# A change to a kernel

A Trainium2 kernel in raw Bass. Each change is traced through the code before it is run; then its result is given, and at the end why.

## The inputs

The reference program's inputs, by name, type and shape:

~~~text
x: float32 [4, 512, 256]
ctx_1024: float32 [4, 512, 256]
L0_ffn_kernel: bfloat16 [256, 256]
L0_ffn_input_scale: float32 [1]
L0_ffn_kernel_scale: float32 [1]
L0_ffn_bias: bfloat16 [256]
L1_xattn_Wq: float32 [256, 256]
L1_xattn_Wkv: float32 [512, 256]
L1_xattn_Wproj: float32 [256, 256]
L1_xattn_bproj: float32 [256]
L1_ffn_router_weight: float32 [8, 256]
L1_ffn_router_bias: float32 [8]
L1_ffn_gate_up_proj: float32 [8, 1024, 256]
L1_ffn_gate_up_proj_bias: float32 [8, 1024]
L1_ffn_down_proj: float32 [8, 256, 512]
L1_ffn_down_proj_bias: float32 [8, 256]
~~~

## The kernel

This version passes the check below. Parts that the changes do not touch are left out, as marked.

~~~python
from contextlib import ExitStack
import concourse.bass as bass
import math
import numpy as np
from concourse import mybir
F32, F16, BF16, I32 = mybir.dt.float32, mybir.dt.float16, mybir.dt.bfloat16, mybir.dt.int32
ALU, ACT, AX = mybir.AluOpType, mybir.ActivationFunctionType, mybir.AxisListType
P = 128
B, S, D = 4, 512, 256
H, HD = 16, 16
T = S // P
KD = D // P
NT = B * T
E, I = 8, 512
# ... lines 15 to 18 left out
QUADS = H // 4
# ... lines 20 to 39 left out
FIRST = NT - T
# ... lines 41 to 46 left out
def tables():
    pos = np.arange(S, dtype=np.float64)
    base = (np.arange(0, HD, 2) + 0.4 * HD) / (1.4 * HD)
    scale = base[None, :] ** (pos / 512.0)[:, None]
# ... lines 51 to 79 left out
    numbers = dict(low_no=np.tile((np.arange(P) - MIDDLE)[None, :, None], (P, 1, FIRST)),
# ... lines 81 to 84 left out
    out["before"] = np.tile((np.arange(E)[None, :] < np.arange(E)[:, None]).astype(np.float32)[None], (P, 1, 1))
# ... lines 86 to 95 left out
def list_parts(raw, raw_next):
    n_no = sum(math.prod(shape) for _, shape in LIST_NO)
    parts = dict(numbers=raw[:, 0:n_no // 2].bitcast(F16))
# ... lines 99 to 110 left out
def choose_experts(dve, done, logit, before, tmp, chosen):
    above, equal, rank, top, expo = tmp
# ... lines 113 to 119 left out
    done(dve.tensor_scalar(chosen.rearrange("p e t -> p t e"), rank[:], TOPK - 0.5, None, ALU.is_lt))
    done(dve.tensor_reduce(top[:], logit, AX.X, ALU.max))
    done(dve.tensor_tensor(expo[:], logit, top[:, :, None].to_broadcast([P, T, E]), ALU.subtract))
def weigh_experts(dve, done, tmp, chosen, combine):
    expo, total = tmp[4], tmp[3]
    done(dve.tensor_tensor(expo[:], expo[:], chosen.rearrange("p e t -> p t e"), ALU.mult))
    done(dve.tensor_reduce(total[:], expo[:], AX.X, ALU.add))
    done(dve.reciprocal(total[:], total[:]))
    done(dve.tensor_tensor(expo[:], expo[:], total[:, :, None].to_broadcast([P, T, E]), ALU.mult))
    done(dve.tensor_scalar(combine, expo[:], 1 / (WS * WS), None, ALU.mult))
def xattn_ffn_moe_kernel(nc, t, out):
# ... lines 131 to 133 left out
    max_d = dram("max_d", (QUADS, 8, S), F16)
    x_d = dram("x_d", (NT, P, D), F32)
    xr_d = dram("xr_d", (NT * P, XW), F32)
    with ExitStack() as both:
# ... lines 138 to 141 left out
        chosen, combine = keep("chosen", [P, E, NT + 1], F16), keep("combine", [P, NT, E])
        base, zero16 = keep("base", [P, E]), keep("zero16", [P, P], F16)
        consts = keep("consts", [P, sum(math.prod(shape) for _, shape in ROUTE_CONSTS)])
        above, equal = (keep(name, [P, T, E * E], F16)[:] for name in ("above", "equal"))
        tmp = above, equal, keep("rank", [P, T, E]), keep("top", [P, T]), keep("expo", [P, T, E])
        routing = logit, chosen, combine, consts, tmp, base, zero16
# ... lines 148 to 153 left out
def early_buffers(sb):
    pair = lambda name, *a: [sb(f"{name}{i}", *a) for i in range(2)]
    return dict(
# ... lines 157 to 173 left out
def phase_a(nc, t, out, stack0_d, stack1_d, max_d, x_d, xr_d, raw, raw_next, w, bias16, routing, ident16, prep):
    with ExitStack() as ctx:
# ... lines 176 to 185 left out
        logit, chosen, combine, consts, tmp, base, zero16 = routing
        route_const = route_parts(consts)
        lists = list_parts(raw, raw_next)
# ... lines 189 to 192 left out
        wp = sb("wp", [P, QUADS, D])
# ... lines 194 to 208 left out
        o_raw, o_t = sb("o_raw", [P, 2, S]), sb("o_t", [P, QUADS, S])
# ... lines 210 to 214 left out
        sc = ctx.enter_context(nc.psum_tensor("sc", [P, 2, 512], F32))
# ... lines 216 to 241 left out
        r_out, r_take, r_back, r_add = (sem(f"r_{n}") for n in ("out", "take", "back", "add"))
# ... lines 243 to 249 left out
        st1_in = [sem(f"st1_in{i}") for i in range(QUADS)]
# ... lines 251 to 254 left out
        m_in = [sem(f"m_in{i}") for i in range(QUADS)]
# ... lines 256 to 260 left out
        den_mm, den_rec, den_spread, den_turn = (sem(f"den_{n}") for n in ("mm", "rec", "spread", "turn"))
        o_norm = sem("o_norm")
        x_bias = sem("x_bias")
        pr_mm, pr_x = sem("pr_mm"), sem("pr_x")
# ... lines 265 to 270 left out
        list_in, list_pre, list_step, list_low, list_mm, list_took = (sem(f"list_{n}") for n in ("in", "pre", "step", "low", "mm", "took"))
        choose_step, rt_exp, weigh_step, share_out = sem("choose_step"), sem("rt_exp"), sem("weigh_step"), sem("share_out")
        flat = lambda ap: ap.rearrange("p t d -> p (t d)")
        heads = lambda ap: ap[:].rearrange("p c (h d) -> p c h d", d=HD)
        LAST = B - 1
        SLOTS = 2 * H
        halves, quads, chunks = range(2), range(QUADS), [(half, c) for half in range(2) for c in range(T)]
        twos = [(half, cc) for half in range(2) for cc in range(2)]
        tiles = [(q, pair, qt) for q in quads for pair in range(2) for qt in range(T)]
        pieces = [(e, i) for e in range(EARLY_E) for i in range(WP)]
        ARGS = {}
        ARGS |= {name: TURN0 for name in ("turn0", "turn0_high", "turn0_low", "turn0_store")}
        ARGS |= {name: halves for name in ("normalise_a", "o_part", "o_rest", "root_a", "rows_high", "rows_low", "stats_a",
                                        "copy_q", "linear", "linear_add", "linear_scale", "o_add", "o_proj",
                                        "stack0", "state", "state_low", "state_sum", "turn3", "turn3_take", "turn4",
                                        "turn4_take", "turn_q", "v", "v_take")}
# ... lines 287 to 292 stand in the diff
        ARGS |= {name: range(SLOTS) for name in ("exp", "score")}
        ARGS |= {name: pieces for name in ("w_high", "w_low")}
        ARGS |= {name: chunks for name in ("r_mask", "r_scores")}
        ARGS |= {name: tiles for name in ("max_reduce", "maxima")}
        ARGS |= {name: range(SLOTS // 2) for name in ("values",)}
        def all_steps():
            placed = [(place, (name, b, arg)) for name, batches in ORDER.items() for b, places in enumerate(batches)
                      for place, arg in zip(places, ARGS.get(name, (0,)))]
            return [step for _, step in sorted(placed, key=lambda s: s[0])]
        BANKS = {"turn0": ("misc", 1), "state": ("misc", 1), "r_outs": ("misc", 1), "r_back": ("misc", 1), "turn_q": ("misc", 1),
                 "linear": ("misc", 1), "turn3": ("misc", 1), "qk": ("misc", 1), "v": ("misc", 1),
                 "den": ("misc", 1), "den_turn": ("misc", 1), "o_proj": ("misc", 1), "o_part": ("misc", 1), "turn4": ("misc", 1), "route": ("misc", 1),
                 "r_scores": ("sc", 2), "maxima": ("sc", 2), "max_turn": ("sc", 1)}
        READ_IN = {"turn0": ("turn0_high", "turn0_low"), "state": ("state_sum",), "r_outs": ("r_take",), "r_back": ("r_add",),
                   "turn_q": ("copy_q",), "linear": ("linear_scale",), "turn3": ("turn3_take",),
                   "qk": ("qk_high", "qk_low"), "v": ("v_take",), "den": ("den_rec",), "den_turn": ("o_norm",),
                   "o_proj": ("o_add",), "turn4": ("turn4_take",), "route": ("route_take",), "r_scores": ("r_mask",),
                   "maxima": ("max_reduce",), "max_turn": ("max_copy",),
                   "o_part": ("o_add",)}
        bank_no = {}
        def last_quad(b, q):
            return (b, q) == (LAST, QUADS - 1)
        def in_ring(step):
            name, b, arg = step
            return name in BANKS and not (name in ("den", "den_turn") and last_quad(b, arg))
        def bank(name, arg, i=0):
            pair, n = bank_no[name, arg]
            return (misc if pair == "misc" else sc)[:, (n + i) % 2, :]
# ... lines 321 to 350 left out
        def _(sp):
# ... lines 352 to 373 left out
            const(wp[:], t["wp_quads"].rearrange("(k p) d -> p k d", k=QUADS))
# ... lines 375 to 384 left out
            assert n_const[0] == N_CONST
# ... lines 386 to 406 left out
            def qk_store(b, n):
                if n == 0:
                    for q in range(QUADS):
# ... lines 410 to 413 left out
            def stack1(b, q):
                sp.wait_ge(st1_out[q // 2], (b + 1) * 4 * 16)
                need(sp, s_mm, b * 64 - 48 + q * 16)
                for w in range(2):
                    for par in range(2):
                        dst = (sq1 if w == 0 else kz1)[par * ROW:par * ROW + KR, q // 2, q % 2 * 2:q % 2 * 2 + 2]
                        sp.dma_start(dst, heads_of(stack1_d, w, q, QUADS, par)).then_inc(st1_in[q], 16)
            def max_store(b, q):
                sp.wait_ge(m_cp, b * QUADS + q + 1)
                need(sp, m_in[q], b * 32)
                sp.dma_start(max_d[q], max_t[:]).then_inc(m_out, 16)
                sp.wait_ge(m_out, (b * QUADS + q + 1) * 16)
# ... lines 426 to 429 left out
            def next_ctx(b, _):
# ... lines 431 to 433 left out
                if b < LAST:
                    load_ctx(b + 1)
            def next_ctx_t(b, _):
                if b < LAST:
# ... lines 438 to 453 left out
            def out_store(b, _):
                sp.wait_ge(pr_x, (b + 1) * 2)
# ... lines 456 to 468 left out
            def share_store(b, _):
                sp.wait_ge(weigh_step, (b + 1) * WEIGH_STEPS)
                sp.dma_start(xr_d.rearrange("(b t p) d -> b p t d", b=B, t=T)[b][:, :, D:],
                             combine[:, b * T:(b + 1) * T, :]).then_inc(share_out, 16)
            def list_load(b, _):
                sp.wait_ge(w_lo, EARLY_E * WP)
                sp.dma_start(lists["numbers"], t["list_no"]).then_inc(list_in, 16)
            run({"list_load": list_load, "share_store": share_store, "turn0_store": turn0_store, "stack0": stack0, "qk_store": qk_store, "stack1": stack1, "max_store": max_store,
                 "next_ctx": next_ctx, "next_ctx_t": next_ctx_t, "next_x": next_x, "x_back": x_back_, "out_store": out_store, "w_load": w_load})
            sp.wait_ge(share_out, LAST * 16)
            sp.wait_ge(x_out, B * 2 * 16)
        @block.gpsimd
        def _(pool):
# ... lines 482 to 486 left out
            pool.memset(chosen[:], 0.0).then_inc(chosen_zero, 1)
# ... lines 488 to 507 left out
            def den_spread_(b, q):
                n = b * QUADS + q
                pool.wait_ge(den_rec, n + 1)
                need(pool, den_turn, n)
# ... lines 512 to 521 left out
        def _(act):
# ... lines 523 to 549 left out
            def turn0_high(b, arg):
# ... lines 551 to 556 left out
                act.activation(t0[w][0][:, half, :], bank("turn0", arg), ACT.Copy).then_inc(t0_hi, 1)
# ... lines 558 to 563 left out
            def r_take_(b, arg):
# ... lines 565 to 568 left out
                act.activation(o_r[:, n % 2, :], bank("r_outs", arg), ACT.Copy).then_inc(r_take, 1)
            def linear_scale(b, u):
# ... lines 571 to 573 left out
                act.activation(y_a[:].rearrange("p t d -> p (t d)"), bank("linear", u), ACT.Copy,
                               scale=s_both[:, 0:1]).then_inc(ffn_y, 1)
            def turn3_take(b, k):
                act.wait_ge(tr3, b * 2 + k + 1)
                need(act, qk_mm, b * 4)
                act.activation(x3[:, k, :], bank("turn3", k), ACT.Copy).then_inc(t3_ok, 1)
            def qk_high(b, n):
                act.wait_ge(qk_mm, b * 4 + n + 1)
                need(act, st1_out[n % 2], (b * 4 + 2 * (n // 2)) * 16)
                act.activation(t1[0][:, n % 2, :], bank("qk", n), ACT.Copy).then_inc(qk_hi, 1)
            def v_take(b, u):
                act.wait_ge(v_mm, b * 2 + u + 1)
                need(act, pv_mm, (b - 1) * SLOTS // 2)
                act.activation(v1[b % 2][:, 2 * u:2 * u + 2, :, 0:HD],
                               bank("v", u).rearrange("p (t h d) -> p t h d", t=2, h=H),
# ... lines 589 to 596 left out
            def o_take_(b, q):
                act.wait_ge(pv_mm, b * SLOTS // 2 + 4 * (q + 1))
                need(act, o_norm, b * QUADS + q - 1)
                act.activation(o_raw[:, q % 2, :], pv[:, q % 2, :], ACT.Copy).then_inc(o_take, 1)
            def turn4_take(b, u):
                act.wait_ge(tr4, b * 2 + u + 1)
                need(act, rt_mm, b)
                act.activation(x4[:, u].rearrange("p k h n -> p (k h n)"), bank("turn4", u).bitcast(F16), ACT.Copy).then_inc(t4_ok, 1)
# ... lines 605 to 610 left out
            def route_exp(b, _):
                act.wait_ge(choose_step, (b + 1) * CHOOSE_STEPS)
                act.activation(tmp[4][:], tmp[4][:], ACT.Exp).then_inc(rt_exp, 1)
# ... lines 614 to 617 left out
        def _(dve):
            def steps(sem_):
                count = [0]
                def done(ins):
                    count[0] += 1
                    ins.then_inc(sem_, 1)
                    dve.wait_ge(sem_, count[0])
                return done, count
# ... lines 626 to 636 left out
            def quantise_weights(b, _):
# ... lines 638 to 641 left out
                done, count = steps(w8_step)
# ... lines 643 to 651 left out
                assert count[0] == W8_STEPS
# ... lines 653 to 693 left out
            def turn0_low(b, arg):
                half, w = arg
                dve.wait_ge(t0_hi, b * 4 + TURN0.index(arg) + 1)
                dve.tensor_tensor(t0[w][1][:, half, :], bank("turn0", arg), t0[w][0][:, half, :],
                                  ALU.subtract).then_inc(t0_lo, 1)
            def state_sum(b, half):
# ... lines 700 to 703 left out
                u = bank("state", half).rearrange("p (c n) -> p c n", c=T)
# ... lines 705 to 714 left out
            def r_mask_(b, arg):
                half, c = arg
                for g in range(2):
# ... lines 718 to 721 left out
                    dve.tensor_tensor(rm[:, m % RM], bank("r_scores", arg, g).rearrange("p (h n) -> p h n", h=4),
                                      causal[:, None, :].to_broadcast([P, 4, P]), ALU.mult).then_inc(r_mask, 1)
            def r_add_(b, arg):
# ... lines 725 to 727 left out
                back = bank("r_back", arg).rearrange("p (t h d) -> p t h d", t=2, d=2 * HD)[:, :, :, 0:HD]
                dve.tensor_tensor(xs, back, xs, ALU.add).then_inc(r_add, 1)
            def quantise(b, i):
                count = [(0, 3, 5)[i]]
                def done(ins):
                    count[0] += 1
                    ins.then_inc(quant, 1)
                    dve.wait_ge(quant, b * QUANT_STEPS + count[0])
# ... lines 736 to 746 left out
                if i == 2:
# ... lines 748 to 750 left out
                    assert count[0] == QUANT_STEPS
            def copy_q(b, k):
                dve.wait_ge(xq_tr, b * 2 + k + 1)
                need(dve, ffn_mm, b * 2)
                dve.tensor_copy(xq_t[:, k, :], bank("turn_q", k)[:, 0:256].bitcast(BF16)).then_inc(xq_cp, 1)
# ... lines 756 to 764 left out
            def qk_low(b, n):
                dve.wait_ge(qk_hi, b * 4 + n + 1)
                dve.tensor_tensor(t1[1][:, n % 2, :], bank("qk", n), t1[0][:, n % 2, :],
# ... lines 768 to 774 left out
            def max_split(b, q):
                n = b * QUADS + q
# ... lines 777 to 782 left out
            def max_copy(b, q):
                n = b * QUADS + q
                dve.wait_ge(m_tr, n + 1)
                need(dve, m_out, n * 16)
                dve.tensor_copy(max_t[:], bank("max_turn", q)[0:8, 0:256].bitcast(F16)).then_inc(m_cp, 1)
            def den_rec_(b, q):
                n = b * QUADS + q
                dve.wait_ge(den_mm, n + 1)
                need(dve, den_spread, n)
                dve.reciprocal(rden[:], (sc[:, 0, :] if last_quad(b, q) else bank("den", q))[:, 0:T * 4]).then_inc(den_rec, 1)
            def o_norm_(b, q):
                dve.wait_ge(den_turn, b * QUADS + q + 1)
                need(dve, pr_mm, b * 2)
                dve.tensor_tensor(o_t[:, q, :], sc[:, 0, :] if last_quad(b, q) else bank("den_turn", q), o_raw[:, q % 2, :], ALU.mult).then_inc(o_norm, 1)
# ... lines 797 to 799 left out
            def o_add(b, u):
# ... lines 801 to 803 left out
                dve.tensor_tensor(xs, bank("o_part" if b == LAST else "o_proj", u), xs, ALU.add).then_inc(pr_x, 1)
            def stats_a(b, u):
                j, n, two = OUT_LN, 2 * b + u, slice(2 * u, 2 * u + 2)
                dve.wait_ge(pr_x, n + 1)
# ... lines 808 to 823 left out
            def route_take(b, _):
                dve.wait_ge(rt_mm, b + 1)
                dve.scalar_tensor_tensor(logit[:, b * T:(b + 1) * T, :], bank("route", 0)[:, 0:T * E].rearrange("p (t e) -> p t e", t=T),
# ... lines 827 to 833 left out
            def counted(sem_, at):
                count = [at]
                def done(ins):
                    count[0] += 1
                    ins.then_inc(sem_, 1)
                    dve.wait_ge(sem_, count[0])
                return done, count
            def list_place(b, _):
                done, _ = counted(list_step, 0)
                pre = sc[:, 1, 0:E * (FIRST + 1)].rearrange("p (e t) -> p e t", e=E)
                dve.wait_ge(list_pre, 1)
                done(dve.tensor_copy(base[:], pre[:, :, FIRST]))
                done(dve.scalar_tensor_tensor(lists["unchosen"], chosen[:, :, 0:FIRST], -1.0,
                                              route_const["behind"][:, None, 0:FIRST].to_broadcast([P, E, FIRST]), ALU.add, ALU.mult))
                done(dve.scalar_tensor_tensor(lists["place"], pre[:, :, 0:FIRST], -MIDDLE, lists["unchosen"], ALU.add, ALU.add))
                done(dve.tensor_scalar(lists["high"], lists["place"], 1 / P, ROUND, ALU.mult, ALU.add))
                done(dve.tensor_scalar(lists["high16"], lists["high"], ROUND, None, ALU.subtract))
                done(dve.scalar_tensor_tensor(lists["low16"], lists["high16"], -float(P), lists["place"], ALU.mult, ALU.add))
            def list_high(b, _):
# ... lines 853 to 855 left out
                done(dve.tensor_tensor(lists["high_token"], lists["high_no"], over(lists["high16"].rearrange("p e t -> p (e t)")), ALU.is_equal))
                done(dve.tensor_tensor(lists["high_token"], lists["high_token"], over(lists["token"]), ALU.mult))
            def list_low_(b, e):
                need(dve, list_mm, e - LOW_HOT + 1)
                dve.tensor_tensor(lists["low_hot"][:, e % LOW_HOT], lists["low_no"],
                                  lists["low16"][:, e, None, :].to_broadcast([P, P, FIRST]), ALU.is_equal).then_inc(list_low, 1)
            def list_take(b, _):
                dve.wait_ge(list_mm, E)
                dve.tensor_copy(lists["rows_first"], sc[:, 1, 256:256 + E * HI]).then_inc(list_took, 1)
            def choose(b, _):
                dve.wait_ge(rt_ok, b + 1)
                dve.wait_ge(chosen_zero, 1)
                need(dve, weigh_step, b * WEIGH_STEPS)
                done, count = counted(choose_step, b * CHOOSE_STEPS)
                tiles_ = slice(b * T, (b + 1) * T)
                choose_experts(dve, done, logit[:, tiles_, :], route_const["before"], tmp, chosen[:, :, tiles_])
                assert count[0] == (b + 1) * CHOOSE_STEPS
            def weigh(b, _):
                dve.wait_ge(rt_exp, b + 1)
                done, count = counted(weigh_step, b * WEIGH_STEPS)
                tiles_ = slice(b * T, (b + 1) * T)
                weigh_experts(dve, done, tmp, chosen[:, :, tiles_], combine[:, tiles_, :])
                assert count[0] == (b + 1) * WEIGH_STEPS
            run({"list_place": list_place, "list_high": list_high, "list_low": list_low_, "list_take": list_take,
# ... lines 880 to 887 left out
        def _(pe):
# ... lines 889 to 894 left out
            def take(name, arg, read_by, i=0):
                last = read[bank_no[name, arg][0]]
                if last[0] is not None:
                    pe.wait_ge(*last[0])
                last[:] = [last[1], read_by]
                return bank(name, arg, i)
            rounds = {"st": True, "sc": 0, "open": None}
            def stay_awake(n):
                if not (rounds["st"] or rounds["sc"]):
                    return
                if rounds["sc"]:
                    pe.wait_ge(m_cp, B * QUADS)
                to = st[:, 0, :] if rounds["st"] else sc[:, 0, :]
                for _ in range(n):
                    pe.matmul(to, ident16[:], ident16[:, None, :].to_broadcast([P, S // P, P]), start=True, stop=True)
# ... lines 910 to 913 left out
            def turn0(b, arg):
                half, w = arg
                to = take("turn0", arg, (t0_lo, b * 4 + TURN0.index(arg) + 1))
                pe.wait_ge(rot_q if w == 0 else rot_k, (b + 1) * 2)
                turn(to, q_r if w == 0 else k_r, half).then_inc(tr0, 1)
            def state_(b, half):
                to = take("state", half, (state_ok, (b * 2 + half) * 5 + 5))
# ... lines 921 to 926 left out
            def r_scores(b, arg):
# ... lines 928 to 932 left out
                to = [take("r_scores", arg, (r_mask, n + par + 1), par) for par in range(2)]
# ... lines 934 to 940 left out
                if b < 2:
                    stay_awake(AWAKE["r_scores"])
            def r_outs(b, arg):
                half, cc = arg
                to = take("r_outs", arg, (r_take, b * 4 + half * 2 + cc + 1))
# ... lines 946 to 962 left out
            def r_back_(b, arg):
                half, cc = arg
                n = b * 4 + half * 2 + cc
                to = take("r_back", arg, (r_add, n + 1))
# ... lines 967 to 970 left out
            def turn_q(b, k):
                to = take("turn_q", k, (xq_cp, b * 2 + k + 1))
# ... lines 973 to 976 left out
            def linear(b, u):
                to = take("linear", u, (ffn_y, b * 2 + u + 1))
# ... lines 979 to 985 left out
            def turn3(b, k):
                if b == 0 and k == 0:
                    stay_awake(AWAKE["turn3"])
                to = take("turn3", k, (t3_ok, b * 2 + k + 1))
                pe.wait_ge(ln_out[2], b + 1)
                turn(to, x_n, k).then_inc(tr3, 1)
            def qk(b, n):
                w, m = 1 - n // 2, n % 2
                to = take("qk", n, (qk_lo, b * 4 + n + 1))
# ... lines 995 to 1002 left out
            def v(b, u):
                to = take("v", u, (v_ok, b * 2 + u + 1))
# ... lines 1005 to 1013 left out
            def maxima(b, arg):
# ... lines 1015 to 1018 left out
                for par in range(2):
                    rows = slice(par * ROW, par * ROW + KR)
                    to = take("maxima", arg, (m_max, n), par)
# ... lines 1022 to 1024 left out
            def max_turn(b, q):
                n = b * QUADS + q
                to = take("max_turn", q, (m_cp, n + 1))
# ... lines 1028 to 1032 left out
                if n == B * QUADS - 1:
# ... lines 1034 to 1037 left out
            def score(b, slot):
# ... lines 1039 to 1052 left out
                else:
                    stay_awake(AWAKE["score"])
                if rounds["sc"] > 1:
                    stay_awake(AWAKE["score"])
                    rounds["sc"] -= 1
            def values(b, n):
# ... lines 1059 to 1061 left out
                if kt == 0:
                    need(pe, o_take, b * QUADS + q - 1)
# ... lines 1064 to 1072 left out
            def den(b, q):
                if not last_quad(b, q):
                    stay_awake(AWAKE["den"])
                to = sc[:, 0, :] if last_quad(b, q) else take("den", q, (den_rec, b * QUADS + q + 1))
                pe.wait_ge(o_take, b * QUADS + q + 1)
                for qt in range(T):
                    ins = pe.matmul(to[:, 4 * qt:4 * qt + 4], o_raw[:, q % 2, qt * P:(qt + 1) * P], pick[:],
                                    start=True, stop=True)
                ins.then_inc(den_mm, 1)
            def den_turn_(b, q):
                if not last_quad(b, q):
                    stay_awake(AWAKE["den_turn"])
                to = sc[:, 0, :] if last_quad(b, q) else take("den_turn", q, (o_norm, b * QUADS + q + 1))
                pe.wait_ge(den_spread, b * QUADS + q + 1)
# ... lines 1087 to 1094 stand in the diff
                                        stop=(q == QUADS - 1), skip_group_check=True)
                return ins
            def o_proj(b, u):
                to = take("o_proj", u, (pr_x, b * 2 + u + 1))
# ... lines 1099 to 1107 stand in the diff
            def turn4(b, u):
                if u == 0:
                    stay_awake(AWAKE["turn4"])
                to = take("turn4", u, (t4_ok, b * 2 + u + 1)).bitcast(F16)
                pe.wait_ge(row_lo, b * 2 + u + 1)
                for k in range(KD):
                    for hl in range(2):
                        for i in range(2):
                            at = (2 * k + hl) * 2 * P + i * P
                            ins = pe.transpose(to[:, at:at + P], x_rows[:, 2 * u + i, hl, k * P:(k + 1) * P], ident16[:])
                ins.then_inc(tr4, 1)
            def route(b, _):
                stay_awake(AWAKE["route"])
                to = take("route", 0, (rt_ok, b + 1))
# ... lines 1122 to 1128 left out
            def list_pre_(b, _):
                pe.wait_ge(m_cp, B * QUADS)
                pe.wait_ge(list_in, 16)
                pe.wait_ge(choose_step, LAST * CHOOSE_STEPS)
                pre = sc[:, 1, 0:E * (FIRST + 1)].rearrange("p (e t) -> p e t", e=E)
                pe.matmul(pre, lists["lower"], chosen[:, :, 0:FIRST + 1], start=True, stop=False, skip_group_check=True)
                for i in range(FIRST):
                    ins = pe.matmul(pre[:, :, i + 1:], lists["ones"], chosen[:, :, i:i + 1].to_broadcast([P, E, FIRST - i]),
                                    start=False, stop=(i == FIRST - 1), skip_group_check=True)
                ins.then_inc(list_pre, 1)
            def list_rows(b, e):
                pe.wait_ge(list_low, e + 1)
                for i in range(FIRST):
                    ins = pe.matmul(sc[:, 1, 256 + e * HI:256 + (e + 1) * HI], lists["low_hot"][:, e % LOW_HOT, :, i],
                                    lists["high_token"][:, :, e * FIRST + i], start=(i == 0), stop=(i == FIRST - 1))
                ins.then_inc(list_mm, 1)
            run({"list_pre": list_pre_, "list_rows": list_rows, "quantise_weights": quantise_weights,
# ... lines 1146 to 1152 stand in the diff
W8_STEPS = 10
QUANT_STEPS = 7
CHOOSE_STEPS, WEIGH_STEPS = 7, 5
def phase_m(nc, t, out, xr_d, w, raw, raw_next, bias16, routing, ident16):
    with ExitStack() as ctx:
        def sb(name, shape, dt=F32):
            return ctx.enter_context(nc.sbuf_tensor(name, shape, dt))
        def sem(name):
# ... lines 1161 to 1167 stand in the diff
        lists = list_parts(raw, raw_next)
        high_hot, high_token = (sb(name, [P, HI, E * T], F16) for name in ("high_hot", "high_token"))
        bias_d, counts = sb("bias_d", [P, E, D]), sb("counts", [P, E])
        unchosen, place, high = (sb(name, [P, E, T]) for name in ("unchosen", "place", "high"))
        high16, low16 = (sb(name, [P, E, T], F16) for name in ("high16", "low16"))
        low_hot = sb("low_hot", [P, E, P, T], F16)
        more, blocks, ends = sb("more", [P, E, E]), sb("blocks", [P, E]), sb("ends", [P, E])
        past, spent, hot = sb("past", [P, NB, E]), sb("spent", [P, NB, E]), sb("hot", [P, NB, E])
        expert, first, column = sb("expert", [P, NB]), sb("first", [P, NB]), sb("column", [P, NB])
        table = sb("table", [P, 2, NB], I32)
        rows = sb("rows", [P, SPARE + 2 * E], I32)
        block_rows, share = sb("block_rows", [P, NB, 2], I32), sb("share", [P, NB, 2])
        share_of, bias_of = sb("share_of", [P, 2, E]), sb("bias_of", [P, 8, E])
# ... lines 1181 to 1189 left out
        tr_ps = ctx.enter_context(nc.psum_tensor("tr_ps", [P, 2, 512], F32))
        bias_in, share_out = sem("bias_in"), sem("m_share_out")
        rt, rt_exp = sem("rt"), sem("m_rt_exp")
        pre_mm = sem("pre_mm")
        low_ok, rows_mm = sem("low_ok"), sem("rows_mm")
        bias_ok, table_ok, rows_ok = sem("bias_ok"), sem("table_ok"), sem("rows_ok")
        list_ok = sem("list_ok")
        g_in = [sem(f"g_in{i}") for i in range(GX)]
        share_of_ok, share_ok = sem("share_of_ok"), sem("share_ok")
        bias_of_ok, bias_put = sem("bias_of_ok"), sem("bias_put")
        x_tr, xt_ok = sem("x_tr"), sem("xt_ok")
        gate_mm, up_mm = sem("gate_mm"), sem("up_mm")
        glu_ok, up_ok, up_cut, prod_ok = sem("glu_ok"), sem("up_ok"), sem("up_cut"), sem("prod_ok")
        h_hi, h_lo = sem("h_hi"), sem("h_lo")
        late_in, late_hi, late_lo = [sem(f"late_in{i}") for i in range(2)], sem("late_hi"), sem("late_lo")
        dn_mm, y_add, y_ok = sem("dn_mm"), sem("y_add"), sem("y_ok")
        y_out = sem("y_out")
        flat = lambda a: a[:].rearrange("p a b -> p (a b)")
        block = ctx.enter_context(nc.Block())
        @block.sync
# ... lines 1210 to 1216 stand in the diff
            sp.wait_ge(rows_ok, len(GROUPS))
            for e in range(EARLY_E, E):
                need(sp, late_lo, (e - EARLY_E - 1) * WP)
                load_expert(sp, t, late_raw[e % 2], late_in[e % 2], e)
        @block.scalar
        def _(act):
            def take_x(i):
                act.wait_ge(x_tr, i + 1)
                need(act, up_mm, 2 * (i - 1))
                act.activation(xt[:, i % 2].rearrange("p k h n -> p (k h n)"), tr_ps[:, i % 2, :].bitcast(F16),
                               ACT.Copy).then_inc(xt_ok, 1)
            def unit(n):
                i, half = n // 2, n % 2
# ... lines 1230 to 1259 left out
            act.wait_ge(rt, CHOOSE_STEPS)
            act.activation(tmp[4][:], tmp[4][:], ACT.Exp).then_inc(rt_exp, 1)
# ... lines 1262 to 1307 left out
                add_rows(i)
            pool.wait_ge(y_out, 32 * NB)
        @block.vector
        def _(dve):
            count = [0]
            def done(ins):
                count[0] += 1
                ins.then_inc(rt, 1)
                dve.wait_ge(rt, count[0])
            pre = tr_ps[:, 0, 0:E * (T + 1)].rearrange("p (e t) -> p e t", e=E)
            over = lambda a: a[:, None, :].to_broadcast([P, HI, E * T])
            choose_experts(dve, done, logit[:, LAST, :], const["before"], tmp, chosen[:, :, LAST])
            done(dve.scalar_tensor_tensor(unchosen[:], chosen[:, :, LAST], -1.0, const["behind"][:, None, LAST].to_broadcast([P, E, T]),
# ... lines 1321 to 1335 stand in the diff
                dve.tensor_tensor(low_hot[:, e], lists["low_no"][:, :, 0:T], low16[:, e, None, :].to_broadcast([P, P, T]),
                                  ALU.is_equal).then_inc(low_ok, 1)
            def take_rows(g):
                first, last = GROUPS[g]
                at = slice(first * HI, last * HI)
                dve.wait_ge(rows_mm, last)
                dve.tensor_tensor(rows[:, at], dn_ps[:, g % 2, at], lists["rows_first"][:, at], ALU.add).then_inc(rows_ok, 1)
                dve.wait_ge(rows_ok, g + 1)
            def lay_table():
                done(dve.tensor_tensor(counts[:], pre[:, :, T], base[:], ALU.add))
                done(dve.tensor_tensor(more[:], counts[:, :, None].to_broadcast([P, E, E]),
                                       const["filled"][:, None, :].to_broadcast([P, E, E]), ALU.is_gt))
                done(dve.tensor_reduce(blocks[:], more[:], AX.X, ALU.add))
                done(dve.tensor_tensor(more[:], const["upto"], blocks[:, None, :].to_broadcast([P, E, E]), ALU.mult))
                done(dve.tensor_reduce(ends[:], more[:], AX.X, ALU.add))
                done(dve.tensor_tensor(past[:], const["block_no"][:, :, None].to_broadcast([P, NB, E]),
                                       ends[:, None, :].to_broadcast([P, NB, E]), ALU.is_ge))
                done(dve.tensor_reduce(expert[:], past[:], AX.X, ALU.add))
                done(dve.tensor_tensor(spent[:], past[:], blocks[:, None, :].to_broadcast([P, NB, E]), ALU.mult))
                done(dve.tensor_reduce(first[:], spent[:], AX.X, ALU.add))
                done(dve.tensor_tensor(first[:], const["block_no"], first[:], ALU.subtract))
                done(dve.tensor_scalar(first[:], first[:], 2.0, None, ALU.mult))
                done(dve.scalar_tensor_tensor(column[:], expert[:], float(HI), first[:], ALU.mult, ALU.add))
                dve.tensor_copy(table[:, 0, :], column[:])
                dve.tensor_scalar(table[:, 1, :], expert[:], E - 1.0, None, ALU.min).then_inc(table_ok, 1)
                dve.tensor_copy(rows[:, SPARE:], const["spare"])
# ... lines 1362 to 1365 left out
            def look_up(k, i, hi):
# ... lines 1367 to 1374 left out
            def list_rows(i):
                at = slice(0, 2) if i == 0 else bass.ds(look_up(0, i, SPARE + 2 * E - 2), 2)
# ... lines 1377 to 1403 left out
                dve.wait_ge(late_hi, n + 1)
                cols = slice(i * WSTEP, (i + 1) * WSTEP)
                dve.scalar_tensor_tensor(w[1][:, e, cols], late_raw[e % 2][:, cols], WS, w[0][:, e, cols],
                                         ALU.mult, ALU.subtract).then_inc(late_lo, 1)
            def collect(i):
                at = slice(0, 1) if i == 0 else bass.ds(look_up(1, i, E - 1), 1)
                if i == 0:
                    dve.wait_ge(bias_ok, 1)
                dve.wait_ge(dn_mm, i + 1)
                need(dve, y_ok, i - 1)
                dve.tensor_tensor(y_raw[:, i % 2], dn_ps[:, i % 2, :].rearrange("p (r d) -> p r d", r=2),
                                  bias_d[:, at, :].to_broadcast([P, 2, D]), ALU.add).then_inc(y_add, 1)
            low_one_hot(0)
# ... lines 1417 to 1430 stand in the diff
            low_half(0)
            unit(1)
            low_half(1)
            take_share(0)
            for i in range(NB):
                if i + 1 < NB:
                    put_bias(i + 1)
                    if 0 <= i - LATE_FROM - 1 < len(LATE_PIECES):
                        late_low(i - LATE_FROM - 1)
                    unit(2 * i + 2)
                    if i + GX + 1 < NB:
                        list_rows(i + GX + 1)
                    low_half(2 * i + 2)
# ... lines 1444 to 1452 left out
        def _(pe):
            WX = ((0, 0), (0, 1), (1, 0))
            regs = {}
            def look_up(i):
# ... lines 1457 to 1466 left out
            def turn_x(i):
                pe.wait_ge(g_in[i % GX], (i // GX + 1) * 32)
                need(pe, xt_ok, i - 1)
                to = tr_ps[:, i % 2, :].bitcast(F16)
                for k in range(KD):
                    for hl in range(2):
                        for r in range(2):
                            src = gx[:, i % GX, r, 0:D].bitcast(F16)[:, hl * D + k * P:hl * D + (k + 1) * P]
                            ins = pe.transpose(to[:, (2 * k + hl) * ROWS + r * P:(2 * k + hl) * ROWS + (r + 1) * P], src, ident16[:])
                ins.then_inc(x_tr, 1)
            def gate_up(i, half):
                pe.wait_ge(xt_ok, i + 1)
                if half == 0 and i in FIRST_BLOCK:
                    pe.wait_ge(late_lo, (FIRST_BLOCK.index(i) + 1) * WP)
                n = 2 * i + half
                for g, (mm, ok) in enumerate(((gate_mm, glu_ok), (up_mm, up_ok))):
                    need(pe, ok, n - 1)
                    for q in range(2):
                        for kd in range(KD):
                            col = kd * 2 * I + g * I + (2 * half + q) * P
                            for j, (wi, xi) in enumerate(WX):
                                ins = pe.matmul(gu_ps[:, 2 * half + g, q * ROWS:(q + 1) * ROWS], weights(i, wi, slice(col, col + P)),
                                                xt[:, i % 2, kd, xi, :], start=(j == 0 and kd == 0),
                                                stop=(j == 2 and kd == KD - 1))
# ... lines 1491 to 1497 stand in the diff
                        pe.wait_ge(h_lo, 2 * i + it // 2 + 1)
                    for j, (wi, hi) in enumerate(WX):
                        for r in range(2):
                            ins = pe.matmul(dn_ps[:, i % 2, r * D:(r + 1) * D],
                                            h16[hi][:, (2 * i + it // 2) % 4, it % 2, r * P:(r + 1) * P],
                                            weights(i, wi, slice(GU + it * D, GU + (it + 1) * D)),
                                            start=(it == 0 and j == 0 and r == 0), stop=(it == IT - 1 and j == 2),
                                            skip_group_check=True)
                ins.then_inc(dn_mm, 1)
            def list_expert(e):
                pe.wait_ge(low_ok, e + 1)
                g = next(g for g, (first, last) in enumerate(GROUPS) if first <= e < last)
                need(pe, rows_ok, g - 1)
                for tile in range(T):
                    ins = pe.matmul(dn_ps[:, g % 2, e * HI:(e + 1) * HI], low_hot[:, e, :, tile], high_token[:, :, e * T + tile],
                                    start=(tile == 0), stop=(tile == T - 1))
                ins.then_inc(rows_mm, 1)
            def stay_awake(n):
                for _ in range(n):
                    pe.matmul(gu_ps[:, 3, :], ident16[:], ident16[:, None, :].to_broadcast([P, 512 // P, P]), start=True, stop=True)
            stay_awake(AWAKE["sums"])
            pe.wait_ge(rt, CHOSEN_STEP)
            pre = tr_ps[:, 0, 0:E * (T + 1)].rearrange("p (e t) -> p e t", e=E)
            pe.matmul(pre, lists["lower"], chosen[:, :, FIRST:], start=True, stop=False, skip_group_check=True)
            for i in range(T):
                ins = pe.matmul(pre[:, :, i + 1:], lists["ones"], chosen[:, :, FIRST + i:FIRST + i + 1].to_broadcast([P, E, T - i]),
# ... lines 1524 to 1538 stand in the diff
            for i in range(NB):
                if i + 1 < NB:
                    look_up(i + 1)
                    gate_up(i + 1, 0)
                if i + 2 < NB:
                    turn_x(i + 2)
                if i + 2 == NB:
                    down(i)
                if i + 1 < NB:
                    gate_up(i + 1, 1)
                if i + 2 != NB:
                    down(i)
LOADS = 6
ROUND = 1.5 * 2.0 ** 23
# ... lines 1553 to 1572 stand in the diff
     "next_ctx": ((76,), (200,), (462,)),
     "stack1": ((138, 147, 159, 165), (363, 381, 428, 487), (707, 713, 719, 801), (967, 979, 1005, 1054)),
     "next_ctx_t": ((39,), (153,), (507,)),
     "next_x": ((116,), (309,), (590,), (901,)),
     "max_store": ((210, 271, 336, 397), (493, 565, 640, 722), (810, 872, 931, 995), (1061, 1114, 1191, 1248)),
     "x_back": ((124,), (698,), (959,), (1214,)),
     "out_store": ((662,), (939,), (1166,), (1306.71,)),
     "w_load": ((1011, 1013, 1079, 1087, 1125),),
     "share_store": ((765,), (1031,), (1215,)),
     "rotate_k": ((3,), (84,), (215,), (489,)),
     "root": ((1, 81, 113), (115, 209, 303), (312, 502, 593), (599, 809, 908)),
     "den_spread": ((279, 375, 443, 506), (585, 682, 758, 821), (881, 966, 1023, 1070), (1163, 1218, 1272, 1300)),
     "root_a": ((632, 632.01), (917, 917.01), (1135, 1135.01), (1305.2, 1305.5)),
# ... lines 1586 to 1639 left out
     "r_scores": ((42, 44, 46, 49, 60, 64, 67, 70), (155, 157, 161, 166, 184, 186, 188, 191), (398, 403, 407, 410,
# ... lines 1641 to 1647 left out
     "turn3": ((117, 119), (310, 320), (629, 641), (915, 922)),
# ... lines 1649 to 1656 left out
     "score": ((219, 221, 223, 237, 240, 246, 252, 256, 286, 294, 299, 304, 313, 325, 331, 340, 354, 371, 378, 390,
# ... lines 1658 to 1667 left out
     "den": ((275, 368, 440, 498), (577, 675, 752, 813), (877, 958, 1018, 1067), (1153, 1212, 1270, 1298)),
     "den_turn": ((281, 387, 446, 580), (608, 687, 760, 826), (883, 977, 1027, 1072), (1173, 1221, 1276, 1301)),
     "o_proj": ((587, 602), (832, 860), (1083, 1090), ()),
     "turn4": ((660, 727), (937, 985), (1168, 1180), (1306.6, 1306.8)),
     "route": ((732,), (993,), (1193,), (1317,)),
# ... lines 1673 to 1702 left out
~~~

## The check

Each version is built for the chip and then run in the instruction-level simulator with its race detector on. The run must end, and the outputs must be finite and agree with the reference within bounds. A version can fail by a data race, a semaphore race, a deadlock, NaN or inf, wrong values, a read of memory that it has not written, or a refusal by the build. The simulator fills memory that was never written with NaN and refuses most reads of bytes that still belong to an earlier tile.

## Change 1, to the kernel above

~~~diff
--- before.py
+++ after.py
@@ -287,6 +287,7 @@
         ARGS |= {name: range(4) for name in ("qk", "qk_high", "qk_low", "qk_store")}
         ARGS |= {name: quads for name in ("den", "den_rec", "den_spread", "den_turn", "max_copy", "max_split",
                                         "max_store", "max_turn", "o_norm", "o_take", "stack1")}
+        ARGS |= {"o_piece": [(0, 1), (1, 1)]}
         ARGS |= {name: range(E) for name in ("w_load", "list_low", "list_rows")}
         ARGS |= {name: range(3) for name in ("normalise", "quantise", "root", "stats")}
         ARGS |= {name: twos for name in ("r_add", "r_back", "r_outs", "r_take")}
@@ -1087,8 +1088,8 @@
                 for qt in range(T):
                     ins = pe.transpose(to[:, qt * P:(qt + 1) * P], rden_rows[:, qt * P:(qt + 1) * P], ident[:])
                 ins.then_inc(den_turn, 1)
-            def project(to, u, quads):
-                for i in range(2):
+            def project(to, u, quads, tiles_=range(2)):
+                for i in tiles_:
                     tok = slice((2 * u + i) * P, (2 * u + i + 1) * P)
                     for q in quads:
                         ins = pe.matmul(to[:, i * D:(i + 1) * D], o_t[:, q, tok], wp[:, q, :], start=(q == 0 and i == 0),
@@ -1099,9 +1100,12 @@
                 pe.wait_ge(o_norm, (b + 1) * QUADS)
                 project(to, u, range(QUADS)).then_inc(pr_mm, 1)
             def o_part(b, u):
-                to = take("o_part", u, (pr_x, b * 2 + u + 1))
+                take("o_part", u, (pr_x, b * 2 + u + 1))
                 pe.wait_ge(o_norm, (b + 1) * QUADS - 1)
-                project(to, u, range(QUADS - 1))
+                o_piece(b, (u, 0))
+            def o_piece(b, arg):
+                u, i = arg
+                project(bank("o_part", u), u, range(QUADS - 1), (i,))
             def o_rest(b, u):
                 pe.wait_ge(o_norm, (b + 1) * QUADS)
                 project(bank("o_part", u), u, (QUADS - 1,)).then_inc(pr_mm, 1)
@@ -1146,7 +1150,7 @@
                  "turn0": turn0, "state": state_, "r_scores": r_scores, "r_outs": r_outs, "r_back": r_back_,
                  "turn_q": turn_q, "linear": linear, "turn3": turn3, "qk": qk, "v": v, "maxima": maxima,
                  "max_turn": max_turn, "score": score, "values": values, "den": den, "den_turn": den_turn_,
-                 "o_proj": o_proj, "o_part": o_part, "o_rest": o_rest, "turn4": turn4, "route": route})
+                 "o_proj": o_proj, "o_part": o_part, "o_piece": o_piece, "o_rest": o_rest, "turn4": turn4, "route": route})
 TURN0 = ((0, 1), (1, 1), (0, 0), (1, 0))
 N_CONST = 11
 CONSTS = 5
@@ -1161,7 +1165,7 @@
             return ctx.enter_context(nc.semaphore(name))
         SPARE = E * HI
         GX = 4
-        GROUPS = ((0, 1), (1, 2), (2, 4), (4, E))
+        GROUPS = ((0, 1), (1, E))
         LAST = slice((B - 1) * T, B * T)
         logit, chosen, combine, consts, tmp, base, zero16 = routing
         const = route_parts(consts)
@@ -1210,7 +1214,7 @@
         def _(sp):
             sp.dma_start(flat(bias_d), t["L1_ffn_down_proj_bias"].rearrange("e d -> (e d)")[None, :]
                          .to_broadcast([P, E * D])).then_inc(bias_in, 16)
-            sp.wait_ge(rt, PLACE_STEPS + WEIGH_STEPS)
+            sp.wait_ge(rt, SHARE_STEPS)
             sp.dma_start(xr_d.rearrange("(t p) c -> p t c", p=P)[:, LAST, D:], combine[:, LAST, :]).then_inc(share_out, 16)
             sp.wait_ge(share_out, 16)
             sp.wait_ge(x_tr, 2)
@@ -1321,15 +1325,14 @@
                                           ALU.add, ALU.mult))
             done(dve.scalar_tensor_tensor(unchosen[:], unchosen[:], -MIDDLE, base[:, :, None].to_broadcast([P, E, T]), ALU.add, ALU.add))
             assert count[0] == CHOOSE_STEPS + 2
+            dve.wait_ge(rt_exp, 1)
+            weigh_experts(dve, done, tmp, chosen[:, :, LAST], combine[:, LAST, :])
+            assert count[0] == SHARE_STEPS
             dve.wait_ge(pre_mm, 1)
             done(dve.tensor_tensor(place[:], pre[:, :, 0:T], unchosen[:], ALU.add))
             done(dve.tensor_scalar(high[:], place[:], 1 / P, ROUND, ALU.mult, ALU.add))
             done(dve.tensor_scalar(high16[:], high[:], ROUND, None, ALU.subtract))
             done(dve.scalar_tensor_tensor(low16[:], high16[:], -float(P), place[:], ALU.mult, ALU.add))
-            assert count[0] == PLACE_STEPS
-            dve.wait_ge(rt_exp, 1)
-            weigh_experts(dve, done, tmp, chosen[:, :, LAST], combine[:, LAST, :])
-            assert count[0] == PLACE_STEPS + WEIGH_STEPS
             done(dve.tensor_tensor(high_hot[:], lists["high_no"][:, :, 0:E * T], over(flat(high16)), ALU.is_equal))
             done(dve.tensor_tensor(high_token[:], high_hot[:], over(lists["token_last"]), ALU.mult))
             def low_one_hot(e):
@@ -1417,14 +1420,12 @@
             low_one_hot(1)
             take_rows(0)
             list_rows(0)
+            for e in range(2, E):
+                low_one_hot(e)
             lay_table()
             put_bias(0)
             take_rows(1)
             list_rows(1)
-            for e in range(2, E):
-                low_one_hot(e)
-            take_rows(2)
-            take_rows(3)
             for i in range(2, GX + 1):
                 list_rows(i)
             unit(0)
@@ -1491,7 +1492,7 @@
                     ins.then_inc(mm, 1)
             def down(i):
                 if i < 2:
-                    pe.wait_ge(rows_ok, 3 + i)
+                    pe.wait_ge(rows_ok, 1 + i)
                 need(pe, y_add, i - 1)
                 for it in range(IT):
                     if it % 2 == 0:
@@ -1524,15 +1525,12 @@
                                 start=False, stop=(i == T - 1), skip_group_check=True)
             ins.then_inc(pre_mm, 1)
             stay_awake(AWAKE["lists"])
-            list_expert(0)
-            list_expert(1)
-            stay_awake(AWAKE["look_up"])
+            for e in range(E):
+                list_expert(e)
+            stay_awake(AWAKE["turn_x"])
+            turn_x(0)
             pe.wait_ge(table_ok, 1)
             look_up(1)
-            stay_awake(AWAKE["turn_x"])
-            turn_x(0)
-            for e in range(2, E):
-                list_expert(e)
             gate_up(0, 0)
             gate_up(0, 1)
             turn_x(1)
@@ -1553,20 +1551,21 @@
 CHOSEN_STEP = 5
 LATE_FROM = 3
 FIRST_BLOCK = [(B * S * TOPK - (E - e) * B * S) // ROWS for e in range(EARLY_E, E)]
-PLACE_STEPS = CHOOSE_STEPS + 6
+SHARE_STEPS = CHOOSE_STEPS + 2 + WEIGH_STEPS
 LOW_HOT = 4
-AWAKE = dict(r_scores=3, turn3=16, score=2, den=3, den_turn=6, o_proj=3, turn4=4, route=3, sums=8, lists=16, look_up=4, turn_x=2)
+AWAKE = dict(r_scores=3, turn3=16, score=2, den=3, den_turn=6, o_proj=3, turn4=0, route=0, sums=8, lists=16, turn_x=6)
 GLU_LIMIT = LIMIT / (1.0 + math.exp(-1.702 * LIMIT))
 ORDER = {
-     "o_part": ((), (), (), (1290.5, 1295.5)),
+     "o_piece": ((), (), (), (1295.5, 1300.4)),
+     "o_part": ((), (), (), (1290.5, 1296.5)),
      "o_rest": ((), (), (), (1303, 1304)),
      "list_load": ((), (), (), (1266.5,)),
      "list_pre": ((), (), (), (1288.1,)),
      "list_place": ((), (), (), (1288.2,)),
      "list_high": ((), (), (), (1288.3,)),
-     "list_low": ((), (), (), (1288.4, 1288.5, 1288.6, 1288.7, 1299.5, 1302.1, 1305.51, 1305.52)),
-     "list_rows": ((), (), (), (1297.5, 1300.4, 1300.5, 1301.5, 1304.1, 1304.2, 1305.53, 1305.54)),
-     "list_take": ((), (), (), (1306.75,)),
+     "list_low": ((), (), (), (1288.4, 1288.5, 1288.6, 1288.7, 1302.1, 1305.51, 1305.52, 1305.53)),
+     "list_rows": ((), (), (), (1300.5, 1301.5, 1304.1, 1304.2, 1304.3, 1304.4, 1306.81, 1306.82)),
+     "list_take": ((), (), (), (1306.95,)),
      "turn0_store": ((10, 16, 28, 32), (94, 99, 132, 144), (232, 249, 350, 377), (541, 561, 636, 658)),
      "stack0": ((36, 52), (142, 168), (369, 412), (653, 740)),
      "qk_store": ((37, 41, 128, 150), (174, 176, 346, 360), (495, 497, 669, 684), (817, 818, 953, 974)),
~~~

### Trace

**Step 1. The diff in order.**
- ARGS gains `"o_piece": [(0, 1), (1, 1)]`.
- `project` gains `tiles_`. `o_part` now projects only tile 0, and `o_piece` projects tile 1 into the same `misc` bank.
- The `run` table on PE gains `o_piece`.
- `GROUPS` goes from four groups to `((0, 1), (1, E))`. It touches `dn_ps` banks, `rows_mm` and `rows_ok`.
- SP waits for `SHARE_STEPS` on `rt` instead of `PLACE_STEPS + WEIGH_STEPS`.
- DVE runs `weigh_experts` before the `place` arithmetic.
- DVE runs `low_one_hot(2..7)` before `lay_table`. `take_rows(2)` and `take_rows(3)` go.
- `down` waits for `rows_ok` at 1 + i.
- PE runs all `list_expert`, then `turn_x(0)`, and only then waits for `table_ok`. This touches `tr_ps[:, 0, :]`.
- Constants: `SHARE_STEPS`, `AWAKE`, and `ORDER` places for `o_piece`, `o_part`, `list_low`, `list_rows`, `list_take`.

**Step 2. Does `o_piece` accumulate correctly?** The places give, on PE: `o_part` u=0 (tile 0) at 1290.5, piece (0,1) at 1295.5, `o_part` u=1 at 1296.5, piece (1,1) at 1300.4, `o_rest` at 1303 and 1304. The start flag is `start=(q == 0 and i == 0)`, so only tile 0's first matmul clears the bank's bits. Tile 1's q=0 matmul finds its columns 256..511 clear and overwrites; q=1 and q=2 add. The Trainium skill's PSUM page states this idiom for groups with disjoint columns. `o_rest` adds q=3 after both pieces, because matmuls complete in program order. The operand `o_t[:, 0..2]` is covered by the earlier wait `(b + 1) * QUADS - 1` = 15 on the same engine. `den` at 1298 and `den_turn` at 1301 are the last quad and use `sc[:, 0, :]`, not this bank.

**Step 3. Can the list steps of the first phase block each other?** With LOW_HOT = 4, `list_low` e needs `list_mm` at e - 3. For e=4 (1302.1) it needs 1, given by rows 0 at 1300.5. For e=5, 6, 7 (1305.51 to 1305.53) it needs 2, 3, 4, given by rows 1, 2, 3 up to 1304.2. `list_rows` 5 at 1304.4 waits for `list_low` at 6, which comes from a later place, 1305.51. DVE must get there without PE work beyond 1304.4. `o_add` needs `o_rest` (1304), already issued; the next printed PE step is `turn4` at 1306.6. Some DVE rows and their places are left out, but no printed wait closes a cycle. Rows 6 and 7 find `list_low` at 8, and `list_take` at 1306.95 waits for `list_mm` at E.

**Step 4. Are the zero AWAKE counts safe?** `range(0)` emits no matmul, and any wait on `m_cp` stays. Nothing printed reads those filler results.

**Step 5. Do the counts on `rt` agree?** CHOOSE_STEPS 7, two `unchosen` operations give 9, five weigh steps give 14. `SHARE_STEPS` = 7 + 2 + 5 = 14. SP therefore stores `combine` after its fifth weigh step. ACT raises `rt_exp` after `rt` reaches 7, so DVE's wait at 9 is satisfiable. `weigh_experts` writes `tmp[4]`, `tmp[3]` and `combine`, none of which the place arithmetic reads. That move closes.

**Step 6. Two groups: banks and waits.** Expert 0 goes to `dn_ps[:, 0]`, experts 1..7 to `dn_ps[:, 1]`, each at columns e*HI. `need(pe, rows_ok, g - 1)` asks for 0 at g=1, and bank 1 needs no earlier group read. `take_rows(0)` waits for `rows_mm` 1 and `take_rows(1)` for 8. `down(0)` writes bank 0 after `rows_ok` 1, and `down(1)` writes bank 1 after `rows_ok` 2, so each follows the read of its bank.

**Step 7. Does SP overwrite list data early?** It loads `late_raw` after `rows_ok` 2. That increment belongs to `take_rows(1)`, which waited for `rows_mm` 8, hence for `low_ok` 8. All reads of `low_no` and `rows_first` are behind it, whichever buffers alias.

**Step 8. What ordered `turn_x(0)` behind the readers of `tr_ps` bank 0?** `pre = tr_ps[:, 0, 0:E * (T + 1)]` is columns 0..39 of bank 0. DVE has two reads of it: `done(dve.tensor_tensor(place[:], pre[:, :, 0:T], ...))`, and in `lay_table` `done(dve.tensor_tensor(counts[:], pre[:, :, T], base[:], ALU.add))`. `turn_x(0)` writes `to = tr_ps[:, 0, :].bitcast(F16)` by transposes covering the same bank from its first column.

Before the change PE did `pe.wait_ge(table_ok, 1)`, `look_up(1)`, then `turn_x(0)`; `table_ok` is raised at the end of `lay_table`, so the `counts` read was finished. After the change `turn_x(0)` comes first and `table_ok` second. The wait that covered the bank's reuse now follows the write.

**Step 9. Does another wait replace it?** Candidates on PE before `turn_x(0)`:
- `list_expert(7)` waits for `low_ok` 8. On DVE that is raised by `low_one_hot(7)`, directly before `lay_table()`. It covers the `place` read, which is earlier, but not `counts`.
- `need(pe, xt_ok, -1)` asks for nothing.
- `need(pe, rows_ok, 0)` asks for nothing.
- `pe.wait_ge(g_in[0], 32)` waits for the gather of block 0. Its row list is made by `list_rows(0)`, which DVE issues before `low_one_hot(2)` and so before `lay_table`. Pool's gather lines are left out; the printed chain reaches only `list_rows(0)`.

In the other direction, `lay_table` waits for nothing from PE. The read and write are therefore unordered by the printed semaphores.

**Step 10. Do the two meet in practice?** After `low_ok` 8 DVE starts `counts`, while PE runs the last `list_expert` matmuls, six filler matmuls, and then the transposes if the gather has landed. The gap may put the read first in time, but no semaphore requires it. If PE wins, `counts` takes transposed token bits; if they overlap, it is a PE write against a VectorE read in one bank and quadrant, which the Trainium skill's PSUM page says hardware neither stalls nor arbitrates.

**Step 11. Remaining places.** `list_rows(1)` follows `take_rows(1)` and `lay_table`, so `rows` and the table are ready. `look_up(1)` on PE still follows `table_ok`, and `gate_up(0, 0)` follows that. No deadlock appears among them.

**Step 12. Weighing.** The one fault found is the lost order between the `counts` read of `tr_ps` bank 0 in `lay_table` and PE's `turn_x(0)` write to it. It is unordered whatever the timing, so the race detector should report it before any value comparison matters. The remaining doubt is an unseen wait in the left-out Pool code. The forecast is a data race.

Verdict before the run: it fails with a data race (chance of passing: 6 in 100).

### Result

The version failed with a data race.

~~~text
PsumBankConflict: PSUM bank conflict (core 0): PE WRITE(tr_ps) and the earlier DVE READ(tr_ps) both use PSUM bank 6, partitions 0-31, and nothing orders them: the earlier instruction is DVE instruction #767 and engine PE is only synchronized with DVE instructions through #766.
Prior Instruction I-8788 : DVE TensorTensor out=[dt.float32@counts_set:[[8, 128], [1, 8]]] in=[dt.float32@tr_ps_set+4:[[1024, 128], [5, 8]], dt.float32@base_set:[[8, 128], [1, 8]]] op=AluOpType.add  update:S[rt]++1
Current Instruction I-10551 :  PE Matmult wait:S[g_in0]>=32 out=[dt.float16@tr_ps_set:[[2048, 128], [1, 128]]] in=[dt.float16@ident16_set:[[128, 128], [1, 128]], dt.float16@gx_set:[[4224, 128], [1, 128]]] start_tensor_calc=True stop_tensor_calc=True is_transpose=True tile_size=(128, 128) tile_position=(0, 0) 
~~~

## Trying a fix

Step 8 found this fault. DVE #767, updating `rt`, is the `counts` read of `tr_ps`; the PE transpose waiting for `g_in0` is `turn_x(0)`. #766 is `low_one_hot(7)`, PE's last sync. A repair must read `counts` before it; moving the read keeps PE's early turn.

~~~diff
--- before.py
+++ after.py
@@ -1331,4 +1331,5 @@
             dve.wait_ge(pre_mm, 1)
             done(dve.tensor_tensor(place[:], pre[:, :, 0:T], unchosen[:], ALU.add))
+            done(dve.tensor_tensor(counts[:], pre[:, :, T], base[:], ALU.add))
             done(dve.tensor_scalar(high[:], place[:], 1 / P, ROUND, ALU.mult, ALU.add))
             done(dve.tensor_scalar(high16[:], high[:], ROUND, None, ALU.subtract))
@@ -1346,5 +1347,4 @@
                 dve.wait_ge(rows_ok, g + 1)
             def lay_table():
-                done(dve.tensor_tensor(counts[:], pre[:, :, T], base[:], ALU.add))
                 done(dve.tensor_tensor(more[:], counts[:, :, None].to_broadcast([P, E, E]),
                                        const["filled"][:, None, :].to_broadcast([P, E, E]), ALU.is_gt))
~~~

Both reads of `pre` now follow `pre_mm` and complete before any `low_one_hot`, so PE's wait for `low_ok` 8 in `list_expert(7)` covers them before `turn_x(0)` writes the bank. The new operation comes after `SHARE_STEPS`, so SP's wait at 14 is unchanged, and the total on `rt` stays the same. `counts` has its own buffer, and `base` is already in use. The remaining risk is a second fault hidden behind the first, perhaps in left-out Pool lines. Chance of passing: 88 in 100.

The patched version passed the check.

The pass confirms that the `counts` read was the only unordered access the check met, and the patched version was not run on a chip. The patch cures the fault: `low_ok` now stands behind both reads of `pre`. It keeps PE's early `turn_x(0)` and gives up only that `counts` ran after the one-hots; one more waited operation now precedes them. Putting `pe.wait_ge(table_ok, 1)` back ahead of `turn_x(0)` would also order the read, but would lose the early turn. So the try's "must" is too strong: reading `counts` before #766 is needed only if PE's early turn is kept without another wait.

## Why change 1 failed

The rule is the Trainium skill's, from its PSUM page: accesses by two engines to one bank and quadrant need a semaphore between them. Before the change, PE's wait for `table_ok` stood ahead of `turn_x(0)`, and `lay_table` raises `table_ok` only after its `counts` read.

Results on a chip could be wrong too (not run): overlapping accesses raise `PSUM_COLLISION` and spoil the read, and a late read takes transposed bits into `counts`.

The trace in hindsight. The forecast was right. Steps 8 and 9 decided it, and both hold. Recounted: 8 × 5 = 40 columns, 7 + 2 + 5 = 14 steps on `rt`, and 4 × 4 − 1 = 15 for `o_norm`.

Step 9 left the gather's chain open, since Pool's lines are left out; the message settles that doubt, because the wait on `g_in0` brings PE no further than DVE's #766. Step 3's claim about the next PE and DVE work rested on left-out rows; the patched version keeps those places and passed, so the simulator finds no deadlock there. The message lists the DVE read as the earlier instruction, which agrees with step 10's guess for the simulated run; for a chip nothing settles it.

To carry over. When a write to a reused PSUM bank is moved ahead of a wait, list every earlier access to that bank by another engine, whichever columns it uses, and find, for each one, a remaining wait that is satisfied only after that access; a wait satisfied by work just before the last access does not cover it.
